# A change to a kernel

A Trainium2 kernel in raw Bass. Each change is traced through the code before it is run; then its result is given, and at the end why.

## The inputs

The reference program's inputs, by name, type and shape:

~~~text
x: float32 [64, 64, 128]
ctx_1024: float32 [64, 64, 128]
mask_BxS2_fk1: float32 [64, 64]
mask_BxS2_ik0: int32 [64, 64]
L0_xattn_Wq: float32 [128, 1024]
L0_xattn_Wk: float32 [128, 1024]
L0_xattn_Wv: float32 [128, 1024]
L0_xattn_Wo: float32 [1024, 128]
L0_ffn_rW1: float32 [128, 512]
L0_ffn_rb1: float32 [512]
L0_ffn_rW2: float32 [512, 512]
L0_ffn_rb2: float32 [512]
L0_ffn_rW3: float32 [512, 8]
L0_ffn_rb3: float32 [8]
L0_ffn_eW1: float32 [8, 128, 512]
L0_ffn_eb1: float32 [8, 512]
L0_ffn_eW2: float32 [8, 512, 128]
L0_ffn_eb2: float32 [8, 128]
L1_xattn_q_w: float32 [128, 128]
L1_xattn_q_b: float32 [128]
L1_xattn_k_w: float32 [128, 128]
L1_xattn_k_b: float32 [128]
L1_xattn_v_w: float32 [128, 128]
L1_xattn_v_b: float32 [128]
L1_ffn_kernel: bfloat16 [128, 128]
L1_ffn_input_scale: float32 [1]
L1_ffn_kernel_scale: float32 [1]
L1_ffn_bias: bfloat16 [128]
L2_xattn_Wq: float32 [128, 128]
L2_xattn_bq: float32 [128]
L2_xattn_Wk: float32 [128, 128]
L2_xattn_bk: float32 [128]
L2_xattn_Wv: float32 [128, 128]
L2_xattn_bv: float32 [128]
L2_xattn_Wo: float32 [128, 128]
L2_xattn_bo: float32 [128]
L2_ffn_router_w: float32 [8, 128]
L2_ffn_w1: float32 [8, 512, 128]
L2_ffn_b1: float32 [8, 512]
L2_ffn_w2: float32 [8, 128, 512]
L2_ffn_b2: float32 [8, 128]
L3_xattn_q_w: float32 [128, 128]
L3_xattn_q_b: float32 [128]
L3_xattn_k_w: float32 [128, 128]
L3_xattn_k_b: float32 [128]
L3_xattn_v_w: float32 [128, 128]
L3_xattn_v_b: float32 [128]
L3_xattn_o_w: float32 [128, 128]
L3_xattn_o_b: float32 [128]
L3_ffn_router_w: float32 [8, 128]
L3_ffn_experts_bias: float32 [8]
L3_ffn_w1: float32 [8, 128, 256]
L3_ffn_w3: float32 [8, 128, 256]
L3_ffn_w2: float32 [8, 256, 128]
L3_ffn_sw1: float32 [1, 128, 256]
L3_ffn_sw3: float32 [1, 128, 256]
L3_ffn_sw2: float32 [1, 256, 128]
~~~

## The kernel

This version passes the check below. Parts that the changes do not touch are left out, as marked.

~~~python
from contextlib import ExitStack
import numpy as np
import concourse.bass as bass
from concourse import mybir
F32 = mybir.dt.float32
F32R = mybir.dt.float32r
BF16 = mybir.dt.bfloat16
U32 = mybir.dt.uint32
I32 = mybir.dt.int32
ALU = mybir.AluOpType
ACT = mybir.ActivationFunctionType
AX = mybir.AxisListType.X
P = 128
# ... lines 14 to 22 left out
UTOK = UNIT * P
EXPERTS = 8
# ... lines 25 to 71 left out
    def inside(self, n):
        return self.i is not None or 0 <= self.off < n
# ... lines 74 to 79 left out
    first = (lag + unroll - 1) // unroll * unroll
# ... lines 81 to 90 left out
    at = u.at(k, c)
# ... lines 92 to 97 left out
        self.bank = [stack.enter_context(nc.psum_tensor(f"bank{n}", [P, 512], F32)) for n in range(8)]
# ... lines 99 to 128 left out
NEWTON_STEPS = 3
# ... lines 130 to 153 left out
def normalize(core, u, out, rstd, sem, k=1, c=0):
    at = u.at(k, c)
    one = slice(at, at + 1) if isinstance(at, int) else bass.ds(at, 1)
    ins = core.nc.vector.tensor_scalar(out, tile_of(core.x, u, k, c), core.mean[:, one], rstd[:, one],
                                       ALU.subtract, ALU.mult)
    if sem is not None:
        ins.then_inc(sem, 1)
def allocate(core, names, stack=None):
    for group in names:
        core.groups[group] = GROUPS[group]
        core.loaded[group] = core.sem("loaded_" + group)
        core.loads[group] = DMA_INC * len(GROUPS[group])
# ... lines 166 to 184 left out
QUARTERS = 4
def quarter_stats(core, dve, q):
    tiles = TILES // QUARTERS
    dve.wait_ge(core.loaded_x[q], DMA_INC)
    for t in range(q * tiles, (q + 1) * tiles):
        ins = core.nc.vector.bn_stats(core.stats[:, t], core.x[:, t])
# ... lines 191 to 193 left out
    core.loaded_x = [core.sem(f"loaded_x{q}") for q in range(QUARTERS)]
    tiles = TILES // QUARTERS
# ... lines 196 to 229 left out
        xhat = sb("xhat", [P, 2, P])
# ... lines 231 to 244 left out
        xhat_ready, xt_made, high_taken, low_taken = sem("xhat_ready"), sem("xt_made"), sem("high_taken"), sem("low_taken")
        q_made, q_taken, k_made, k_taken = sem("q_made"), sem("q_taken"), sem("k_made"), sem("k_taken")
        v_made, v_taken = sem("v_made"), sem("v_taken")
# ... lines 248 to 251 left out
        settled, tile_stats = sem("settled"), sem("tile_stats")
        s_bank, p_bank, t_bank, o_bank = core.bank[0:2], core.bank[2:4], core.bank[4:6], core.bank[6:8]
# ... lines 254 to 429 left out
                def project(bank, chunks, high, low, rows_high, rows_low, made):
                    for k, f in enumerate(chunks):
                        at, out = slice(f * P, f * P + P), bank[:, k * 2 * P:(k + 1) * 2 * P]
                        nc.tensor.matmul(out, high[:, at], rows_high[:], start=True, stop=False)
                        nc.tensor.matmul(out, low[:, at], rows_high[:], start=False, stop=False)
                        ins = nc.tensor.matmul(out, high[:, at], rows_low[:], start=False, stop=True)
                    ins.then_inc(made, 1)
# ... lines 437 to 520 left out
                            ins = nc.tensor.transpose(t_bank[0][:, t * P:(t + 1) * P], xhat[:, t], w["ident"][:])
# ... lines 522 to 526 left out
        core.nc.tensor.matmul(bank[:], core.w["route_lower"][:], moving, start=True, stop=True)
DUOS = TILES // 2
def duo_of(buffer, u):
    at = u.at(2, 0)
    span = slice(at, at + 2) if isinstance(at, int) else bass.ds(at, 2)
    return buffer[:, span, :]
def narrow_attention(core, name, over_keys, masked_keys, later=(), early=True):
# ... lines 534 to 546 left out
        xhat = [sb(f"xhat{n}", [P, 2, P]) for n in range(2)]
        x_t = sb("x_t", [P, 2 * P])
# ... lines 549 to 573 left out
        xhat_ready, xt_made, xt_taken = sem("xhat_ready"), sem("xt_made"), sem("xt_taken")
# ... lines 575 to 577 left out
        v_made, v_taken = sem("v_made"), sem("v_taken")
# ... lines 579 to 583 left out
        pt_bank = core.bank[4:6]
        p_bank = core.bank[6]
        h_bank = core.bank[7] if over_keys else core.bank[4]
# ... lines 587 to 705 left out
                def tops(u, banks):
                    for j in banks:
                        if j == 0:
                            dve.wait_ge(scored, u.at(1, 1))
                        nc.vector.tensor_reduce(top[:, j], s_bank[j][:].rearrange("p (n k) -> p n k", k=SEQ), AX, ALU.max
                                                ).then_inc(topped, 1)
# ... lines 712 to 888 left out
                        ins = nc.tensor.transpose(h_bank[:, t * P:(t + 1) * P], heads[:, t], w["ident"][:])
                    ins.then_inc(ht_made, 1)
                def x_back(u):
                    pe.wait_ge(xhat_ready, u.at(1, 1))
                    if u.past(2):
                        pe.wait_ge(v_taken, u.at(1, -1))
                    if u.past(1):
                        pe.wait_ge(qk_taken, u.at(2, 0))
                    for t in range(2):
                        ins = nc.tensor.transpose(p_bank[:, t * P:(t + 1) * P], xhat[u.parity][:, t], w["ident"][:])
                    ins.then_inc(xt_made, 1)
# ... lines 900 to 912 left out
                def outputs(u):
                    pe.wait_ge(ht_taken, u.at(1, 1))
                    if over_keys:
                        for t in range(2):
                            ins = nc.tensor.matmul(y_of(t), heads_t[:, t], w[name + "_wo"][:], start=True, stop=True)
                    else:
                        if u.past(1):
                            pe.wait_ge(added, u.at(1, 0))
                        terms = [(g, x) for g in range(2) for x in range(2)]
                        for t in range(2):
                            for n, (g, x) in enumerate(terms):
                                for b in range(2):
                                    ins = nc.tensor.matmul(y_bank[half(b), 256 + t * P:256 + (t + 1) * P],
                                                           heads_t[:, t, g, half(x)], rows_w[:, g, x, b],
                                                           start=(n == 0), stop=(n == len(terms) - 1))
                    ins.then_inc(made_y, 1)
                def project(u):
                    pe.wait_ge(xt_taken, u.at(1, 1))
                    pe.wait_ge(ctx_landed[u.off % 4], u.minus(u.off % 4).at(4, DMA_INC))
                    context = ctx[u.off % 4][:].rearrange(flat)
                    rows, cols = (x_t[:], context) if over_keys else (context, x_t[:])
                    nc.tensor.matmul(p_bank[:, 256:512], w[col_w][:], cols, start=True, stop=True)
                    nc.tensor.matmul(p_bank[:, 0:256], w[row_w][:], rows, start=True, stop=True).then_inc(projected, 1)
# ... lines 936 to 1017 left out
    at = u.at(UNIT, 0)
# ... lines 1019 to 1061 left out
        xt_made, xt_taken, made_y, y_cast = sem("xt_made"), sem("xt_taken"), sem("made_y"), sem("y_cast")
# ... lines 1063 to 1075 left out
                nc.vector.tensor_copy(ident_bf[:], w["ident"][:])
# ... lines 1077 to 1203 left out
BLOCKS = 2 * TILES + EXPERTS
# ... lines 1205 to 1209 left out
def sparse_experts(core, name, out=None):
# ... lines 1211 to 1222 left out
    with ExitStack() as stack:
# ... lines 1224 to 1226 left out
        xhat = [sb(f"xhat{n}", [P, UNIT, P]) for n in range(4)]
        logits_t = [sb(f"logits_t{n}", [P, P]) for n in range(2)]
        x_t = sb("x_t", [P, UNITS if gated else 2, UTOK])
        logits = sb("logits", [P, TILES, EXPERTS])
        match = sb("match", [P, TILES, EXPERTS])
        best = sb("best", [P, 2, TILES])
        first = sb("first", [P, TILES])
        one_hot = sb("one_hot", [P, 2, TILES, EXPERTS])
        chosen = sb("chosen", [P, TILES * EXPERTS], BF16)
        per_tile = sb("per_tile", [P, 2])
        before = sb("before", [P, 2, (TILES + 1) * EXPERTS], BF16)
# ... lines 1238 to 1241 left out
        ranks = sb("ranks", [P, TILES, EXPERTS])
        placed = sb("placed", [P, 2, TILES, EXPERTS])
# ... lines 1244 to 1254 left out
        dest, source = sb("dest", [P, BLOCKS], U32), sb("source", [P, BLOCKS], U32)
# ... lines 1256 to 1269 left out
        xt_made, xt_taken = sem("xt_made"), sem("xt_taken")
        lt_made, lt_taken, logits_made = sem("lt_made"), sem("lt_taken"), sem("logits_made")
        route, counted, ranked = sem("route"), sem("counted"), sem("ranked")
# ... lines 1273 to 1291 left out
        place = {b: n for n, (routed, b) in enumerate(order) if routed}
        items = lambda n: order[n] if 0 <= n < len(order) else None
        with nc.Block() as block:
# ... lines 1295 to 1334 left out
            def _(dve):
# ... lines 1336 to 1435 left out
                for n in range(len(order) + 2):
# ... lines 1437 to 1443 left out
                    if items(n - 2):
                        m = n - 2
                        routed, b = items(m)
# ... lines 1447 to 1481 left out
            def _(act):
                arrived(core, act, name, "route")
                def take_logits(u):
                    act.wait_ge(lt_made, u + 1)
                    if u >= 2:
                        act.wait_ge(logits_made, u - 1)
                    nc.scalar.copy(logits_t[u % 2][:], lt_bank[u % 2][:, 0:P]).then_inc(lt_taken, 1)
                for u in range(UNITS):
                    act.wait_ge(xt_made, u + 1)
                    if u >= 2 and not gated:
                        act.wait_ge(lt_made, u - 1)
                    nc.scalar.copy(x_t[:, u if gated else u % 2], core.bank[u % 2][:]).then_inc(xt_taken, 1)
# ... lines 1494 to 1505 left out
                def stage(b):
                    e = act.value_load(expert_of[0:1, b:b + 1], min_val=first_e, max_val=first_e + EXPERTS - 1)
                    if b >= STAGED:
                        act.wait_ge(y_taken, place[b - STAGED] + 1)
# ... lines 1510 to 1515 left out
                for n in range(len(order) + 1):
                    if items(n) and items(n)[0]:
                        b = items(n)[1]
                        act.wait_ge(turned, b + 1)
                        if b >= 2:
                            act.wait_ge(hid_made, place[b - 2] + 1)
                        nc.scalar.copy(xb_t[b % 2][:], turn_bank[b % 2][:, 0:P]).then_inc(turn_taken, 1)
                    if items(n - 1):
                        m = n - 1
                        routed, b = items(m)
# ... lines 1526 to 1549 left out
            def _(pe):
                arrived(core, pe, "ident", name, "route")
                def make_logits(u):
                    pe.wait_ge(xt_taken, u + 1)
                    if u >= 2:
                        pe.wait_ge(lt_taken, u - 1)
                    for t in range(UNIT):
                        ins = nc.tensor.matmul(lt_bank[u % 2][32 * t:32 * t + 32, 0:P], w[name + "_rw"][:],
                                               x_t[:, u if gated else u % 2, t * P:(t + 1) * P], start=True, stop=True)
                    ins.then_inc(lt_made, 1)
                def turn_logits(u):
                    pe.wait_ge(lt_taken, u + 1)
                    at = u % (UNITS // 2) * P
                    nc.tensor.transpose(logits_bank[2 * u // UNITS][:, at:at + P], logits_t[u % 2][:], w["ident"][:]).then_inc(logits_made, 1)
                for u in range(UNITS + 2):
                    if u < UNITS:
                        pe.wait_ge(xhat_ready, u + 1)
                        if u >= 2:
                            pe.wait_ge(xt_taken, u - 1)
                        for t in range(UNIT):
                            ins = nc.tensor.transpose(core.bank[u % 2][:, t * P:(t + 1) * P], xhat[u % 4][:, t], w["ident"][:])
                        ins.then_inc(xt_made, 1)
# ... lines 1572 to 1578 left out
                    ins = nc.tensor.matmul(rank_bank[:, 300 + c:301 + c], chosen[:, c * P:(c + 1) * P], w["route_ones"][:, 0:1],
                                           start=True, stop=True)
# ... lines 1581 to 1584 left out
                    nc.tensor.matmul(rank_bank[:, at], w["route_ones"][:], before[:, c, at], start=(c == 0), stop=False)
                nc.tensor.matmul(rank_bank[:, at], w["route_lower"][:], chosen[:], start=False, stop=True)
                at = slice(rank_cols, rank_cols + EXPERTS)
                for c in range(2):
                    ins = nc.tensor.matmul(rank_bank[:, at], w["route_ones"][:], before[:, c, at], start=(c == 0), stop=(c == 1))
                ins.then_inc(ranked, 1)
# ... lines 1591 to 1601 left out
                for n in range(len(order) + 2):
                    if items(n) and items(n)[0]:
# ... lines 1604 to 1607 left out
                        nc.tensor.transpose(turn_bank[b % 2][:, 0:P], x_rows[b % GATHERS][:], w["ident"][:]).then_inc(turned, 1)
                    if items(n - 1):
                        m = n - 1
                        routed, b = items(m)
# ... lines 1612 to 1624 left out
                    if items(n - 2):
                        m = n - 2
                        routed, b = items(m)
# ... lines 1628 to 1637 left out
QUAD = 4
# ... lines 1639 to 1641 left out
class Dispatch:
    def __init__(self, core, stack):
        sb = lambda n, shape, dt=F32: core.sb("moe3_" + n, shape, dt, stack)
        self.xhat = sb("xhat", [P, TILES, ROW])
        self.x_t = sb("x_t", [P, UNITS, UTOK])
        self.logits = [sb(f"logits{n}", [P, QUAD, EXPERTS]) for n in range(2)]
        self.match = sb("match", [P, QUAD, EXPERTS])
        self.best = sb("best", [P, 2, QUAD])
        self.first = sb("first", [P, QUAD])
        self.one_hot = [sb(f"one_hot{n}", [P, 2, QUAD, EXPERTS]) for n in range(2)]
        self.chosen = [sb(f"chosen{n}", [P, QUAD, EXPERTS], BF16) for n in range(2)]
        self.tally = sb("tally", [P, EXPERTS])
        self.seen = [sb(f"seen{n}", [P, EXPERTS], BF16) for n in range(2)]
        self.ranks = sb("ranks", [P, QUAD, EXPERTS])
        self.placed = sb("placed", [P, 2, QUAD, EXPERTS])
# ... lines 1657 to 1661 left out
        self.sent = [core.sem(f"moe3_sent{n}") for n in range(QUAD)]
        self.bumped = core.sem("moe3_bumped")
    def send(self, core, pool, g, k, after):
        nc = core.nc
        tiles = slice(QUAD * g, QUAD * g + QUAD)
        pool.wait_ge(self.slotted, g + 1)
        if k == 1:
            for t in range(QUAD):
                pool.wait_ge(self.sent[t], after * DMA_INC)
            nc.gpsimd.tensor_copy(self.xhat[:, tiles, P].bitcast(U32), core.w["route_dest"][:, 1, tiles]).then_inc(self.bumped, 1)
# ... lines 1672 to 1677 left out
def dispatching_attention(core, d):
# ... lines 1679 to 1684 left out
    with ExitStack() as stack:
# ... lines 1686 to 1689 left out
        xhat = [sb(f"xhat{n}", [P, 2, P]) for n in range(2)]
        x_t = sb("x_t", [P, 2 * P])
# ... lines 1692 to 1705 left out
        xhat_ready, xt_made, xt_taken = sem("xhat_ready"), sem("xt_made"), sem("xt_taken")
        projected, qk_taken, spread = sem("projected"), sem("qk_taken"), sem("spread")
        scored, topped, shifted, exped = sem("scored"), sem("topped"), sem("shifted"), sem("exped")
        v_made, v_taken = sem("v_made"), sem("v_taken")
# ... lines 1710 to 1714 left out
        quad_normed, row_ready, rt_made, rt_taken = sem("quad_normed"), sem("row_ready"), sem("rt_made"), sem("rt_taken")
        logits_made, logits_taken = sem("logits_made"), sem("logits_taken")
        chosen_made, ranked, rank_taken, seen_made = sem("chosen_made"), sem("ranked"), sem("rank_taken"), sem("seen_made")
# ... lines 1718 to 1724 stand in the diff
            @block.sync
            def _(sp):
# ... lines 1727 to 1731 left out
            def _(pool):
# ... lines 1733 to 1740 left out
                nc.gpsimd.memset(d.xhat[:, :, P:ROW], 0.0).then_inc(filled, 1)
                arrived(core, pool, "const", "dispatch")
                pool.wait_ge(filled, 1)
                nc.gpsimd.tensor_copy(d.xhat[:, :, P].bitcast(U32), w["route_dest"][:, 0]).then_inc(d.bumped, 1)
# ... lines 1745 to 1747 left out
                for s in range(STEPS_ALL):
# ... lines 1749 to 1756 left out
                    if inside(c):
                        if c >= 2:
# ... lines 1759 to 1766 stand in the diff
            @block.vector
            def _(dve):
# ... lines 1769 to 1775 left out
                def settled():
                    dve.wait_ge(pick_link, picks[0])
                def norm_part(g, part):
                    tiles = slice(QUAD * g, QUAD * g + QUAD)
# ... lines 1780 to 1808 left out
                    else:
                        nc.vector.scalar_tensor_tensor(d.shift[:, tiles], mean, -1.0, rstd, ALU.mult, ALU.mult).then_inc(quad_normed, 1)
                NORM_PARTS = 7 + 3 * NEWTON_STEPS
                def norm_parts(g, first, last):
                    if g in range(QUADS):
                        for part in range(first, last):
                            norm_part(g, part)
                def choose_part(g, part):
                    logits, one_hot = d.logits[g % 2], d.one_hot[g % 2]
# ... lines 1818 to 1820 left out
                    if part == 0 or part == 6:
                        if part == 0:
                            dve.wait_ge(logits_taken, 2 * g + 2)
# ... lines 1824 to 1834 left out
                    elif part == 5:
                        mark(nc.vector.scalar_tensor_tensor(logits[:], one_hot[:, 0], MASKED, logits[:], ALU.mult, ALU.add))
                    else:
                        nc.vector.tensor_tensor(d.apart[:, QUAD * g:QUAD * g + QUAD], d.best[:, 1], d.best[:, 0], ALU.subtract)
                        if g >= 2:
                            dve.wait_ge(ranked, g - 1)
                        nc.vector.tensor_tensor(d.chosen[g % 2][:], one_hot[:, 0], one_hot[:, 1], ALU.add).then_inc(chosen_made, 1)
                CHOOSE_PARTS = 12
                def choose_parts(g, first, last):
# ... lines 1844 to 1857 stand in the diff
                    dve.wait_ge(chosen_made, g + 1)
                    settled()
                    mark(nc.vector.tensor_reduce(d.tally[:], d.chosen[g % 2][:].rearrange("p t e -> p e t"), AX, ALU.add))
                    settled()
                    dve.wait_ge(seen_made, g + 1)
# ... lines 1863 to 1873 stand in the diff
                                                 ALU.mult))
                    settled()
                    mark(nc.vector.tensor_reduce(d.pos[:].rearrange("p k t -> p (k t)"), d.placed[:].rearrange("p k t e -> p (k t) e"),
                                                 AX, ALU.add))
                    settled()
                    nc.vector.tensor_copy(d.slot[:, :, QUAD * g:QUAD * g + QUAD], d.pos[:]).then_inc(d.slotted, 1)
                norm_scale(core, dve, FIRST_HALF)
                def shifts(tiles):
                    nc.vector.scalar_tensor_tensor(shift[:, tiles], core.mean[:, tiles], -1.0, core.rstd[:, tiles],
# ... lines 1883 to 1889 left out
                nc.vector.memset(d.seen[0][:], 0.0).then_inc(seen_made, 1)
                def tops(u, banks):
                    for j in banks:
                        if j == 0:
                            dve.wait_ge(scored, u + 1)
                        nc.vector.tensor_reduce(top[:, j], s_bank[j][:].rearrange("p (n k) -> p n k", k=SEQ), AX, ALU.max
                                                ).then_inc(topped, 1)
# ... lines 1897 to 1904 left out
                        ins.then_inc(shifted, 1)
                for s in range(STEPS_ALL):
# ... lines 1907 to 1968 stand in the diff
                act.wait_ge(norm_ready, 1)
                def row(u):
                    act.wait_ge(quad_normed, u // 2 + 1)
                    for t in range(2 * u, 2 * u + 2):
                        ins = nc.scalar.activation(d.xhat[:, t, 0:P], core.x[:, t], ACT.Identity, bias=d.shift[:, t:t + 1],
                                                   scale=core.rstd[:, t:t + 1])
                    ins.then_inc(row_ready, 1)
# ... lines 1976 to 1994 stand in the diff
                            if n == 0 and c >= 1:
                                act.wait_ge(headed, 2 * c - 1 + t)
                            nc.scalar.copy(probs_t[t][:, 4 * n:4 * n + 4].rearrange("p f q -> p (f q)"), pt_bank[n][:]
                                           ).then_inc(pt_taken, 1)
# ... lines 1999 to 2006 stand in the diff
                        nc.scalar.activation(col_t[p % 2][:], p_bank[:, 256:512], ACT.Identity, bias=w["attn3_bk"][:, 0:1]).then_inc(qk_taken, 1)
                        nc.scalar.activation(row_t[p % 2][:].rearrange(flat), p_bank[:, 0:256], ACT.Identity, bias=w["attn3_bq"][:, 0:1]
                                             ).then_inc(qk_taken, 1)
                    if inside(s):
                        if s >= 2:
                            act.wait_ge(xt_made, s - 1)
                        for t in range(2):
                            at = 2 * s + t
                            ins = nc.scalar.activation(xhat[s % 2][:, t], core.x[:, at], ACT.Identity, bias=shift[:, at:at + 1],
# ... lines 2016 to 2019 left out
                    if inside(b):
# ... lines 2021 to 2025 left out
                        for h2 in range(2):
                            rows = slice(SEQ * h2, SEQ * h2 + SEQ)
                            ins = nc.scalar.copy(v_bd[b % 2][rows, :, :, :, h2, 0:hd].rearrange("p t b f d -> p (t b f) d"),
                                                 p_bank[rows, 0:256].rearrange("p (n d) -> p n d", d=hd))
# ... lines 2030 to 2038 stand in the diff
                            part = probs[b % 2][:, t].rearrange("p h k -> p (h k)")
                            nc.scalar.activation(part, part, ACT.Exp, scale=scale).then_inc(exped, 1)
                row(14)
                row(15)
                take_rows(13, 14, 2)
            @block.tensor
            def _(pe):
                arrived(core, pe, "ident", name, "moe3", "route")
# ... lines 2047 to 2060 left out
                    ins.then_inc(scored, 1)
                def heads_back(u):
                    pe.wait_ge(normed, u + 1)
# ... lines 2064 to 2079 stand in the diff
                def probs_back(u, t):
                    pe.wait_ge(exped, 2 * u + 1 + t)
                    for n in range(2):
# ... lines 2083 to 2085 left out
                            pe.wait_ge(pt_taken, 4 * u - 1 + n)
                        for g in range(4):
                            f = 4 * n + g
# ... lines 2089 to 2096 stand in the diff
                def project(u):
                    pe.wait_ge(xt_taken, u + 1)
                    pe.wait_ge(ctx_landed[u % 4], (u // 4 + 1) * DMA_INC)
                    nc.tensor.matmul(p_bank[:, 256:512], w["attn3_wk"][:], ctx[u % 4][:].rearrange(flat), start=True, stop=True)
                    nc.tensor.matmul(p_bank[:, 0:256], w["attn3_wq"][:], x_t[:], start=True, stop=True).then_inc(projected, 1)
                def values(u):
# ... lines 2103 to 2110 stand in the diff
                                at = (2 * t + b) * SEQ
                                ins = nc.tensor.matmul(p_bank[half(h2), at:at + SEQ], ctx[u % 4][:, t, half(b)],
                                                       w["attn3_wv"][:, half(h2)], start=True, stop=True)
                    ins.then_inc(v_made, 1)
                def attend(u, t):
                    if t == 0:
                        pe.wait_ge(v_taken, u + 1)
                        if u >= 1:
                            pe.wait_ge(added, u)
                    for n in range(2):
                        pe.wait_ge(pt_taken, 4 * u + 2 * t + n + 1)
                        for g in range(4):
                            f = 4 * n + g
                            for b in range(2):
                                at = (t * PAIRS + f) * 2 * (hd + 1)
# ... lines 2126 to 2184 stand in the diff
                    if s == 2:
# ... lines 2186 to 2201 stand in the diff
    nc, w = core.nc, core.w
    name = "moe3"
# ... lines 2204 to 2210 left out
    with ExitStack() as stack:
# ... lines 2212 to 2244 left out
        place = {b: n for n, (routed, b) in enumerate(order) if routed}
        items = lambda n: order[n] if 0 <= n < len(order) else None
        with nc.Block() as block:
# ... lines 2248 to 2271 left out
            def _(pool):
# ... lines 2273 to 2276 left out
                for b in range(BLOCKS):
                    pool.wait_ge(landed[b % LOADS], (b // LOADS + 1) * DMA_INC)
                    pool.wait_ge(y_taken, place[b] + 1)
# ... lines 2280 to 2283 left out
            def _(dve):
# ... lines 2285 to 2290 left out
                def finish(m):
                    routed, b = items(m)
# ... lines 2293 to 2345 left out
            def _(act):
                nc.scalar.activation(lean[:], d.apart[:], ACT.Tanh, scale=0.5).then_inc(leaned, 1)
                def stage(b):
                    e = act.value_load(known_at[0:1, 0, b:b + 1], min_val=first_e, max_val=first_e + EXPERTS - 1)
                    if b >= STAGED:
                        act.wait_ge(y_taken, place[b - STAGED] + 1)
                    nc.scalar.copy(staged[b % STAGED][:], w["moe3_pack"][:, bass.ds(e, 1), :].rearrange("p a c -> p (a c)")
                                   ).then_inc(staged_w, 1)
                for n in range(len(order) + 1):
                    if items(n) and items(n)[0]:
                        b = items(n)[1]
                        act.wait_ge(turned, b + 1)
                        if b >= 2:
                            act.wait_ge(hid_made, place[b - 2] + 1)
                        nc.scalar.copy(xb_t[b % 2][:], turn_bank[b % 2][:, 0:P]).then_inc(turn_taken, 1)
# ... lines 2361 to 2381 left out
            def _(pe):
                nc.tensor.matmul(count_bank[:, 0:EXPERTS], w["route_ones"][:], d.seen[QUADS % 2][:], start=True, stop=True).then_inc(counted, 1)
# ... lines 2384 to 2386 left out
                        ins = nc.tensor.matmul(spell_bank[0:1, k * P:(k + 1) * P], place_of[:, k:k + 1], w["ident"][:], start=True, stop=True)
                    ins.then_inc(spelled, 1)
                for n in range(len(order) + 2):
                    if items(n) and items(n)[0]:
# ... lines 2391 to 2396 left out
                        nc.tensor.transpose(turn_bank[b % 2][:, 0:P], x_rows[b % LOADS][:, 0:P], w["ident"][:]).then_inc(turned, 1)
                    if items(n - 1):
                        m = n - 1
                        routed, b = items(m)
# ... lines 2401 to 2415 left out
                    if items(n - 2):
                        m = n - 2
                        routed, b = items(m)
# ... lines 2419 to 2429 left out
        self.ring, self.at = ring, {}
# ... lines 2431 to 2452 left out
    def add(self, name, key, count, first=0):
# ... lines 2454 to 2470 left out
def capacity_experts(core):
# ... lines 2472 to 2476 left out
    with ExitStack() as stack:
        sb = lambda n, shape, dt=F32: core.sb(f"moe0_{n}", shape, dt, stack)
        sem = lambda n: core.stage_sem(f"moe0_{n}")
        xhat = [sb(f"xhat{n}", [P, UNIT, P]) for n in range(3)]
# ... lines 2481 to 2491 left out
        chosen = sb("chosen", [P, UNIT, EXPERTS])
# ... lines 2493 to 2507 left out
        lt_made, lt_taken, logits_made = sem("lt_made"), sem("lt_taken"), sem("logits_made")
        route, squashed, placed = sem("route"), sem("squashed"), sem("placed")
        outs_made, outs_taken, unit_stats_made = sem("outs_made"), sem("outs_taken"), sem("unit_stats_made")
        settled = sem("settled")
# ... lines 2512 to 2514 left out
        with nc.Block() as block:
# ... lines 2516 to 2536 left out
            def _(dve):
# ... lines 2538 to 2556 left out
                def outputs(pair):
                    g, e = 2 * pair // EXPERTS, 2 * pair % EXPERTS
                    dve.wait_ge(outs_made, pair + 1)
                    if g >= 2 and e == 0:
                        last = GROUP * (g - 1) - 1
                        dve.wait_ge(made[uses.bank("output", last, 1)], uses.past("output", last, 1))
                    nc.vector.tensor_tensor(
                        slots_y[g % 2][:, :, e:e + 2].rearrange("p t e s -> p e t s"),
                        out_banks[pair % 2][:, 0:2 * GCOLS].rearrange("p (e t s) -> p e t s", e=2, s=SLOTS),
                        w["moe0_b2"][:, e:e + 2].unsqueeze(2).unsqueeze(2).to_broadcast([P, 2, GROUP * UNIT, SLOTS]),
                        ALU.add).then_inc(outs_taken, 1)
# ... lines 2568 to 2575 left out
                def choose(u):
                    logits = small[:, 0:UNIT * EXPERTS].rearrange("p (t e) -> p t e", t=UNIT)
# ... lines 2578 to 2776 left out
                            ins = nc.tensor.transpose(t_bank[:, t * P:t * P + P], xhat[s % 3][:, t], w["ident"][:])
# ... lines 2778 to 2814 left out
                        nc.tensor.matmul(small[:, 0:UNIT * EXPERTS], w["earlier"][:], chosen[:].rearrange("p t e -> p (t e)"),
                                         start=True, stop=True).then_inc(placed, 1)
# ... lines 2817 to 2858 left out
        core = Core(nc, stack, args)
        small = ["const", "attn1", "moe_const", "route", "dispatch", "fp8", "attn2", "attn3"]
        allocate(core, ["ident"] + small)
        core.rows, core.cleared = nc.dram_tensor("moe3_rows", (SLOT_SPACE, ROW), F32).ap(), core.sem("moe3_cleared")
# ... lines 2863 to 2930 left out
    earlier = (token[:, None] // SEQ == token[None, :] // SEQ) & (token[:, None] < token[None, :])
# ... lines 2932 to 2987 left out
~~~

## The check

Each version is built for the chip and then run in the instruction-level simulator with its race detector on. The run must end, and the outputs must be finite and agree with the reference within bounds. A version can fail by a data race, a semaphore race, a deadlock, NaN or inf, wrong values, a read of memory that it has not written, or a refusal by the build. The simulator fills memory that was never written with NaN and refuses most reads of bytes that still belong to an earlier tile.

## Change 1, to the kernel above

~~~diff
--- before.py
+++ after.py
@@ -1718,7 +1718,9 @@
         s_bank, pt_bank, p_bank, h_bank = core.bank[0:4], core.bank[4:6], core.bank[6], core.bank[7]
         y_of = lambda t: h_bank[:, 256 + t * P:256 + (t + 1) * P]
         row_of = lambda v: v.rearrange("p (t e) -> p t e", e=EXPERTS)
-        rank_of = row_of(p_bank[:, 64:64 + QUAD * EXPERTS])
+        LOGITS_AT, RANKS_AT = 288, 320
+        small_bank = lambda late: pt_bank[0] if late else h_bank
+        rank_of = lambda late: row_of(small_bank(late)[:, RANKS_AT:RANKS_AT + QUAD * EXPERTS])
         inside = lambda u: 0 <= u < DUOS
         pair = lambda buffer, u: buffer[:, 2 * u:2 * u + 2]
         with nc.Block() as block:
@@ -1759,8 +1761,8 @@
                             pool.wait_ge(added, c - 1)
                         nc.gpsimd.tensor_tensor(based[c % 2][:], pair(core.x, c), constant[:].unsqueeze(1).to_broadcast([P, 2, P]),
                                                 ALU.add).then_inc(based_ready, 1)
-                    if s >= 9 and (s - 9) // 2 < 5:
-                        g, k = (s - 9) // 2, (s - 9) % 2
+                    if s >= 10:
+                        g, k = (s - 10) // 2, s % 2
                         d.send(core, pool, g, k, 2 * g + 1)
                 d.send(core, pool, 5, 0, None)
                 d.send(core, pool, 5, 1, 11)
@@ -1844,14 +1846,12 @@
                     if g in range(QUADS):
                         for part in range(first, last):
                             choose_part(g, part)
-                def take_logits(n, tiles, at, ranks_made=0):
+                def take_logits(n, tiles, at, late):
                     dve.wait_ge(logits_made, n + 1)
-                    if ranks_made >= 1:
-                        dve.wait_ge(ranked, ranks_made)
                     g, t = at // QUAD, at % QUAD
                     if g >= 2:
                         dve.wait_ge(chosen_made, g - 1)
-                    nc.vector.tensor_tensor(d.logits[g % 2][:, t:t + tiles], row_of(p_bank[:, 0:tiles * EXPERTS]),
+                    nc.vector.tensor_tensor(d.logits[g % 2][:, t:t + tiles], row_of(small_bank(late)[:, LOGITS_AT:LOGITS_AT + tiles * EXPERTS]),
                                             w["moe3_rb"][:].unsqueeze(1).to_broadcast([P, tiles, EXPERTS]), ALU.add
                                             ).then_inc(logits_taken, tiles // 2)
                 def tally(g):
@@ -1863,11 +1863,11 @@
                     if g >= 1:
                         dve.wait_ge(ranked, g)
                     nc.vector.tensor_tensor(d.seen[(g + 1) % 2][:], d.seen[g % 2][:], d.tally[:], ALU.add).then_inc(seen_made, 1)
-                def place(g):
+                def place(g, late):
                     one_hot = d.one_hot[g % 2]
                     dve.wait_ge(ranked, g + 1)
                     settled()
-                    nc.vector.tensor_tensor(d.ranks[:], rank_of, w["route_region"][:].unsqueeze(1).to_broadcast([P, QUAD, EXPERTS]),
+                    nc.vector.tensor_tensor(d.ranks[:], rank_of(late), w["route_region"][:].unsqueeze(1).to_broadcast([P, QUAD, EXPERTS]),
                                             ALU.add).then_inc(rank_taken, 1)
                     dve.wait_ge(rank_taken, g + 1)
                     mark(nc.vector.tensor_tensor(d.placed[:], one_hot[:], d.ranks[:].unsqueeze(1).to_broadcast([P, 2, QUAD, EXPERTS]),
@@ -1907,62 +1907,78 @@
                     f, b = s - 4, s - 2
                     norming = (s - 5) // 2 if s % 2 == 1 else None
                     spilled = (s - 6) // 2 if s % 2 == 0 else None
-                    choosing = (s - 8) // 2 if s % 2 == 0 else 6 if s == 19 else None
+                    choosing = (s - 9) // 2 if s % 2 == 1 else None
                     if inside(f):
                         pv = h_bank[:, 0:2 * HEADS * (hd + 1)].rearrange("p (n d) -> p n d", d=hd + 1)
                         dve.wait_ge(headed, 2 * f + 2)
+                        if s >= 8:
+                            dve.wait_ge(logits_made, s - 7)
+                        if s >= 10:
+                            dve.wait_ge(ranked, (s - 8) // 2)
                         nc.vector.reciprocal(inverse[:], pv[:, :, hd]).then_inc(inverted, 1)
                         dve.wait_ge(inverted, f + 1)
                         nc.vector.tensor_tensor(
                             heads[:].rearrange("p t (h d) -> p (t h) d", d=hd), pv[:, :, 0:hd],
                             inverse[:].unsqueeze(2).to_broadcast([P, 2 * HEADS, hd]), ALU.mult).then_inc(normed, 1)
-                    norm_parts(spilled, 11, 13)
+                    if s >= 8:
+                        take_logits(s - 8, 2, 2 * (s - 8), False)
+                    if s >= 10 and s % 2 == 0:
+                        place((s - 10) // 2, False)
+                    choose_parts(choosing, 0, 1)
+                    norm_parts(spilled, 7, 9)
                     if inside(b):
                         tops(b, (0,))
-                    norm_parts(spilled, 13, 14)
+                    choose_parts(choosing, 1, 3)
+                    norm_parts(spilled, 9, 11)
                     if inside(b):
                         tops(b, (1,))
-                    norm_parts(spilled, 14, 15)
-                    norm_parts(spilled, 15, NORM_PARTS)
-                    if 0 <= s - 7 < 12:
-                        take_logits(s - 7, 2, 2 * (s - 7), max(s - 7, 0) // 2)
-                    if s == 19:
-                        take_logits(12, 4, 24, 6)
-                    if s >= 9 and s % 2 == 1:
-                        place((s - 9) // 2)
-                    choose_parts(choosing, 0, 1)
+                    choose_parts(choosing, 3, 5)
+                    norm_parts(spilled, 11, 13)
                     if inside(f):
                         dve.wait_ge(made_y, f + 1)
                         dve.wait_ge(based_ready, f + 1)
                         nc.vector.tensor_tensor(pair(core.x, f).rearrange(flat), h_bank[:, 256:512], based[f % 2][:].rearrange(flat),
                                                 ALU.add).then_inc(added, 1)
-                        choose_parts(choosing, 1, 2)
+                        choose_parts(choosing, 5, 6)
+                        norm_parts(spilled, 13, 14)
                         dve.wait_ge(added, f + 1)
                         nc.vector.bn_stats(core.stats[:, 2 * f], core.x[:, 2 * f])
                         nc.vector.bn_stats(core.stats[:, 2 * f + 1], core.x[:, 2 * f + 1]).then_inc(duo_stats_made, 1)
                     else:
-                        choose_parts(choosing, 1, 2)
+                        choose_parts(choosing, 5, 6)
+                        norm_parts(spilled, 13, 14)
+                    choose_parts(choosing, 6, 7)
+                    norm_parts(spilled, 14, 15)
+                    if inside(b):
+                        tops(b, (2,))
+                    choose_parts(choosing, 7, 9)
+                    norm_parts(spilled, 15, NORM_PARTS)
                     norm_parts(norming, 0, 1)
-                    choose_parts(choosing, 2, 3)
-                    for j in (2, 3):
-                        if inside(b):
-                            tops(b, (j,))
-                        norm_parts(norming, 2 * j - 3, 2 * j - 1)
-                        choose_parts(choosing, 2 * j - 1, 2 * j + 1)
+                    if inside(b):
+                        tops(b, (3,))
+                    choose_parts(choosing, 9, 11)
+                    norm_parts(norming, 1, 2)
                     for j in range(4):
                         if inside(b):
                             shift_down(b, j)
+                        if j == 0:
+                            choose_parts(choosing, 11, 12)
                         if j < 3:
-                            norm_parts(norming, 5 + 2 * j, 7 + 2 * j)
-                            choose_parts(choosing, (7, 9, 11)[j], (9, 11, 12)[j])
+                            norm_parts(norming, 2 + j, 3 + j)
+                    norm_parts(norming, 5, 7)
                     if choosing in range(QUADS):
                         tally(choosing)
-                norm_parts(7, 11, NORM_PARTS)
-                place(6)
-                take_logits(13, 4, 28)
+                norm_parts(7, 7, NORM_PARTS)
+                dve.wait_ge(ranked, 6)
+                take_logits(12, 4, 24, True)
+                place(5, True)
+                choose_parts(6, 0, CHOOSE_PARTS)
+                tally(6)
+                place(6, True)
+                take_logits(13, 4, 28, True)
                 choose_parts(7, 0, CHOOSE_PARTS)
                 tally(7)
-                place(7)
+                place(7, True)
             @block.scalar
             def _(act):
                 arrived(core, act, name)
@@ -1976,19 +1992,17 @@
                 def take_rows(n, first, count):
                     act.wait_ge(rt_made, n + 1)
                     at = first % 2 * 2 * P
-                    source = p_bank[:, 256:512] if count == 1 else p_bank[:]
-                    nc.scalar.copy(d.x_t[:, first // 2, at:at + 2 * P * count], source).then_inc(rt_taken, 1)
+                    nc.scalar.copy(d.x_t[:, first // 2, at:at + 2 * P * count], pt_bank[1][:, 0:2 * P * count]).then_inc(rt_taken, 1)
                 for s in range(STEPS_ALL):
                     f, c, b, p = s - 4, s - 3, s - 2, s - 1
                     if s == 3:
                         act.wait_ge(norm_ready, 2)
-                    if 0 <= s - 7 < 12:
-                        take_rows(s - 7, s - 7, 1)
-                    if s == 19:
-                        take_rows(12, 12, 2)
                     if inside(f):
                         act.wait_ge(ht_made, f + 1)
                         nc.scalar.copy(heads_t[:].rearrange(flat), h_bank[:, 0:256]).then_inc(ht_taken, 1)
+                    if inside(p):
+                        act.wait_ge(xt_made, p + 1)
+                        nc.scalar.copy(x_t[:], p_bank[:, 0:256]).then_inc(xt_taken, 1)
                     def take_probs(t):
                         for n in range(2):
                             act.wait_ge(pt_made, 4 * c + 2 * t + n + 1)
@@ -1999,8 +2013,6 @@
                     if inside(c):
                         take_probs(0)
                     if inside(p):
-                        act.wait_ge(xt_made, p + 1)
-                        nc.scalar.copy(x_t[:], p_bank[:, 0:256]).then_inc(xt_taken, 1)
                         act.wait_ge(projected, p + 1)
                         if p >= 2:
                             act.wait_ge(scored, p - 1)
@@ -2030,9 +2042,11 @@
                         ins.then_inc(v_taken, 1)
                     if 0 <= s - 6 < 12:
                         row(s - 6)
+                        take_rows(s - 6, s - 6, 1)
                     if s == 18:
                         row(12)
                         row(13)
+                        take_rows(12, 12, 2)
                     if inside(b):
                         act.wait_ge(shifted, b + 1)
                         for t in range(2):
@@ -2064,16 +2078,12 @@
                     for t in range(2):
                         ins = nc.tensor.transpose(h_bank[:, t * P:(t + 1) * P], heads[:, t], w["ident"][:])
                     ins.then_inc(ht_made, 1)
-                def x_back(u, routed, placed):
+                def x_back(u):
                     pe.wait_ge(xhat_ready, u + 1)
                     if u >= 2:
                         pe.wait_ge(v_taken, u - 1)
                     if u >= 1:
                         pe.wait_ge(qk_taken, 2 * u)
-                    if routed >= 1:
-                        pe.wait_ge(logits_taken, routed)
-                    if placed >= 1:
-                        pe.wait_ge(rank_taken, placed)
                     for t in range(2):
                         ins = nc.tensor.transpose(p_bank[:, t * P:(t + 1) * P], xhat[u % 2][:, t], w["ident"][:])
                     ins.then_inc(xt_made, 1)
@@ -2089,8 +2099,12 @@
                             ins = nc.tensor.transpose(pt_bank[n][:, g * P:g * P + P],
                                                       probs[u % 2][:, t, 2 * f:2 * f + 2].rearrange("p h k -> p (h k)"), w["ident"][:])
                         ins.then_inc(pt_made, 1)
-                def outputs(u):
+                def outputs(u, routed, placed):
                     pe.wait_ge(ht_taken, u + 1)
+                    if routed >= 1:
+                        pe.wait_ge(logits_taken, routed)
+                    if placed >= 1:
+                        pe.wait_ge(rank_taken, placed)
                     for t in range(2):
                         ins = nc.tensor.matmul(y_of(t), heads_t[:, t], w["attn3_wo"][:], start=True, stop=True)
                     ins.then_inc(made_y, 1)
@@ -2103,8 +2117,6 @@
                     pe.wait_ge(qk_taken, min(2 * u + 4, 2 * DUOS))
                     if u == DUOS - 1:
                         pe.wait_ge(v_taken, u)
-                        pe.wait_ge(logits_taken, 11)
-                        pe.wait_ge(rank_taken, 5)
                     for t in range(2):
                         for b in range(2):
                             for h2 in range(2):
@@ -2126,59 +2138,45 @@
                                 ins = nc.tensor.matmul(h_bank[half(b), at:at + 2 * (hd + 1)], probs_t[t][:, f, half(b)],
                                                        v_bd[u % 2][:, t, b, f].rearrange("p h d -> p (h d)"), start=True, stop=True)
                     ins.then_inc(headed, 1)
-                def rows_back(u, at, routed, placed, values_taken):
+                def rows_back(u, at):
                     pe.wait_ge(row_ready, u + 1)
-                    pe.wait_ge(v_taken, values_taken)
-                    if routed >= 1:
-                        pe.wait_ge(logits_taken, routed)
-                    if placed >= 1:
-                        pe.wait_ge(rank_taken, placed)
                     for t in range(2):
-                        ins = nc.tensor.transpose(p_bank[:, at + t * P:at + t * P + P], d.xhat[:, 2 * u + t, 0:P], w["ident"][:])
+                        ins = nc.tensor.transpose(pt_bank[1][:, at + t * P:at + t * P + P], d.xhat[:, 2 * u + t, 0:P], w["ident"][:])
                     return ins
-                def make_logits(n, first, count):
+                def make_logits(n, first, count, late):
                     pe.wait_ge(rt_taken, n + 1)
                     for t in range(2 * count):
-                        at = first % 2 * 2 * P + t * P
-                        ins = nc.tensor.matmul(p_bank[:, t * EXPERTS:(t + 1) * EXPERTS], d.x_t[:, first // 2, at:at + P],
+                        at, to = first % 2 * 2 * P + t * P, LOGITS_AT + t * EXPERTS
+                        ins = nc.tensor.matmul(small_bank(late)[:, to:to + EXPERTS], d.x_t[:, first // 2, at:at + P],
                                                w["moe3_rw"][:, 0:EXPERTS], start=True, stop=True)
                     ins.then_inc(logits_made, 1)
-                def rank(g):
+                def rank(g, late):
                     pe.wait_ge(chosen_made, g + 1)
                     pe.wait_ge(seen_made, g + 1)
-                    chosen, seen = d.chosen[g % 2], d.seen[g % 2]
-                    nc.tensor.matmul(rank_of, w["route_lower"][:], chosen[:], start=True, stop=False)
+                    chosen, seen, out = d.chosen[g % 2], d.seen[g % 2], rank_of(late)
+                    nc.tensor.matmul(out, w["route_lower"][:], chosen[:], start=True, stop=False)
                     for t in range(1, QUAD):
-                        nc.tensor.matmul(rank_of[:, t:QUAD], w["route_ones"][:], chosen[:, 0:QUAD - t], start=False, stop=False)
-                    nc.tensor.matmul(rank_of, w["route_ones"][:], seen[:].unsqueeze(1).to_broadcast([P, QUAD, EXPERTS]),
+                        nc.tensor.matmul(out[:, t:QUAD], w["route_ones"][:], chosen[:, 0:QUAD - t], start=False, stop=False)
+                    nc.tensor.matmul(out, w["route_ones"][:], seen[:].unsqueeze(1).to_broadcast([P, QUAD, EXPERTS]),
                                      start=False, stop=True).then_inc(ranked, 1)
                 for s in range(STEPS_ALL):
                     f, c, b, p = s - 4, s - 3, s - 2, s - 1
-                    routed = min(max(s - 6, 0), 12)
-                    placed = max((s - 7) // 2, 0)
                     if inside(b):
                         scores(b)
                     if inside(f):
                         heads_back(f)
+                    if inside(p):
+                        x_back(p)
                     if inside(c):
                         probs_back(c, 0)
-                    if 0 <= s - 7 < 12:
-                        make_logits(s - 7, s - 7, 1)
-                    if s == 19:
-                        make_logits(12, 12, 2)
-                    if s >= 9 and s % 2 == 1:
-                        rank((s - 9) // 2)
                     if inside(f):
-                        outputs(f)
+                        outputs(f, max(s - 7, 0), max((s - 8) // 2, 0))
                     if inside(p):
-                        x_back(p, routed, placed)
+                        project(p)
                     if s == 1:
                         keep_warm(core, s_bank[3], 4)
                     if inside(c):
                         attend(c, 0)
-                    if inside(p):
-                        project(p)
-                    if inside(c):
                         probs_back(c, 1)
                     if inside(b):
                         values(b)
@@ -2186,16 +2184,26 @@
                         keep_warm(core, core.bank[5], 4)
                     if inside(c):
                         attend(c, 1)
+                    if 0 <= s - 7 < 12:
+                        make_logits(s - 7, s - 7, 1, False)
+                    if s >= 9 and s % 2 == 1 and s < 19:
+                        rank((s - 9) // 2, False)
                     if 0 <= s - 6 < 12:
-                        rows_back(s - 6, 256, routed, placed, min(s - 1, DUOS)).then_inc(rt_made, 1)
+                        rows_back(s - 6, 0).then_inc(rt_made, 1)
                     if s == 18:
-                        rows_back(12, 0, routed, placed, DUOS)
-                        rows_back(13, 256, routed, placed, DUOS).then_inc(rt_made, 1)
-                rank(6)
-                rows_back(14, 0, 14, 7, DUOS)
-                rows_back(15, 256, 14, 7, DUOS).then_inc(rt_made, 1)
-                make_logits(13, 14, 2)
-                rank(7)
+                        rows_back(12, 0)
+                        rows_back(13, 256).then_inc(rt_made, 1)
+                make_logits(12, 12, 2, True)
+                rank(5, True)
+                rows_back(14, 0)
+                rows_back(15, 256).then_inc(rt_made, 1)
+                pe.wait_ge(logits_taken, 14)
+                pe.wait_ge(rank_taken, 6)
+                rank(6, True)
+                pe.wait_ge(rank_taken, 7)
+                make_logits(13, 14, 2, True)
+                pe.wait_ge(logits_taken, 16)
+                rank(7, True)
 SHARED_FIRST = 16
 LOADS = 16
 def dispatched_experts(core, d, out):
~~~

### Trace

1. The diff, hunk by hunk.
 - 1718: `rank_of` moves from `p_bank` columns 64.. to columns 320..351 of `small_bank(late)`: bank 7 (`h_bank`) or bank 4 (`pt_bank[0]`). Logits go to columns 288...
 - 1759: pool `send` starts at s >= 10, with k = s % 2.
 - 1844, 1863: `take_logits` and `place` take `late`; the `ranked` wait leaves `take_logits`.
 - 1907: DVE order; new waits on `logits_made` and `ranked` before reading `pv`; new tail.
 - 1976 to 2030: ACT `take_rows` reads `pt_bank[1]` (bank 5), right after `row`; x_t copy earlier.
 - 2064 to 2186: PE: `x_back` and `values` lose waits, `outputs` gains them, row transposes go to bank 5, logits and ranks to bank 7, then bank 4 late.

2. Column layout in bank 7. Heads transposes use 0:256. `attend` writes `at = (t * PAIRS + f) * 2 * (hd + 1)`. With f in 0..7, PAIRS is 8, so there are 16 heads over P=128 and hd = 8, giving 2*16*9 = 288 columns, 0:288. `y_of` uses 256:512. Logits occupy 288:304 (count 1, two tiles of 8) or 288:320 (count 2); ranks 320:352. Logits and ranks overlap only `y`, not `pv`. All are within 512.

3. PE order in step s: scores(b), heads_back(f), x_back(p), probs_back(c,0), outputs(f), project(p), attend(c,0), probs_back(c,1), values(b), attend(c,1), make_logits(s-7), rank, rows_back(s-6). DUOS: row(14), row(15) are the last duos, so 16. STEPS_ALL: f = s-4 reaches 15 at s = 19, so the loop is taken as s = 0..19 (`s == 19` was the old last step; the old tail `rank(6)` fits).

4. Does make_logits at step s overwrite `y` before DVE reads it? `y` of f = s-4 is read by `added`, count s-3. attend(c,0) with c = s-3 waits `added >= u` = s-3 for t == 0, so inside c, i.e. s <= 18, the y read is complete. At s = 19, c = 16 is out, but the `0 <= s - 7 < 12` limit ends at s = 18, and `s < 19` excludes rank. Closed by `pe.wait_ge(added, u)`.

5. Is bank 7 shared by PE writes and DVE reads at once? PE: attend(c,1), make_logits(s-7), rank run consecutively. DVE at step s+1 waits `headed >= 2f+2`, then `logits_made >= (s+1)-7`, which is n+1 for n = s-7: n+1 = s-6. Match. `ranked >= (s'-8)//2` at s' = s+1: at s' = 10, 1, and rank(0) ran at s = 9. At s' = 11: (3)//2 = 1, at s' = 12: 2, rank(1) at s = 11. Match. At s' = 9, no rank yet. At s' = 8 `logits_made >= 1`, make_logits(0) at s = 7. Good. At s' = 19, ranked >= 5; rank(4) ran at s = 17. Good.
 Next PE write of bank 7 after this: heads_back(f) of the same step waits `normed >= u+1`, which follows the pv reads. But DVE `take_logits` then `place` read bank 7 columns 288:352 while heads_back transposes into the same bank, columns 0:256. That is a PE write next to a DVE read of the same bank × quadrant, which the Trainium skill's PSUM page calls a collision whether or not the columns are disjoint.

6. Question: does anything order heads_back(f) against `take_logits(s-8)` at step s?
 DVE: reciprocal, multiply `.then_inc(normed, 1)`, then `take_logits` reading `h_bank[:, 288:304]`, `place` reading `h_bank[:, 320:352]`.
 PE: scores(b), heads_back: `pe.wait_ge(normed, u + 1)` then (left-out lines 2064 on, one or two) transposes into `h_bank[:, t*P:...]`. The waits for `logits_taken` and `rank_taken` stand only in `outputs`: `pe.wait_ge(logits_taken, routed)`, routed = s-7. So the transposes may run with `take_logits` in flight, unless the left-out line 2063 waits; its arguments show no routed count. 7. Correction to step 6: nothing is hidden. `def heads_back(u):` and `pe.wait_ge(normed, u + 1)` are followed directly by line 2064, `for t in range(2):` in the diff. So `normed` is heads_back's own only wait. An indirect order is sought: scores(b), ahead of it in step s, is tied to the previous DVE step's reads, not to take_logits of step s. `outputs` comes later in PE program order.
 First trip, s = 8: f = 4. DVE passes `logits_made >= 1`, issues the multiply (normed = 5), then take_logits(0), whose own wait `logits_made >= 1` is already met; `g >= 2` is false. PE meets `normed >= 5` and issues transposes into bank 7. Both start from the same event. Middle trip, s = 12: take_logits(4) and place(1) follow normed = 9, with heads_back(8) released by the same count. Last trip, s = 19: take_logits(11) against heads_back(15). The hazard repeats in each of these twelve steps.

8. ACT side of the same bank. `nc.scalar.copy(heads_t..., h_bank[:, 0:256])` waits only `ht_made`, so its read may also meet DVE's `place` read of bank 7. The PSUM page counts read against read by two engines as a collision too.

9. Bank 5 reuse. rows_back(s-6) follows attend(c,1), whose `pt_taken` wait covers ACT's reads. The next probs_back(c,0) into `pt_bank[1]` waits `exped >= 2u+1`; ACT issues that exp after `take_rows` in the same step, and ScalarE is strict FIFO. At s = 18, b is out, but no probs_back follows at s = 19; rows 14 and 15 come after make_logits(12)'s `rt_taken >= 13`. Closed.

10. Deadlock check. ACT's `take_rows(s-6)` waits for PE's end of step s; PE there needs `pt_taken` and `v_taken`, which ACT gave before it, and rank's `chosen_made`, from DVE `choose_parts(choosing, 11, 12)`. For g = (s-9)/2, choose waits `logits_taken >= 2g+2 = s-7`, reached by take_logits(s-8) in that step. `row(s-6)` needs quad_normed (s-6)//2+1; the spilled parts of the even step supply it before DVE needs anything later from ACT. No cycle is found in printed lines.

11. Part counts. NORM_PARTS = 16: 0..7 in the odd step, 7..16 in the next even step; quad 7 finishes at `norm_parts(7, 7, NORM_PARTS)`. Choose parts 0..12 are consecutive. choosing runs 0..5 at s = 9..19; 6 and 7 are in the tail. Complete.

12. Tail and `outputs`. logits_taken totals 12 + 2 = 14, matching `pe.wait_ge(logits_taken, 14)`; rank_taken 6 matches place(0..4) and place(5, True). `outputs` at s = 10 waits logits_taken 3 and rank_taken 1, from take_logits(2) and place(0), both before DVE's wait on `made_y`. In bank 4, make_logits(13) waits rank_taken 7 and rank(7) waits logits_taken 16, so PE writes are kept apart from reads of other columns. Late writes to bank 4 follow attend(15,1). Closed.

13. p_bank without the old waits. x_back(p) still waits v_taken s-2 and qk_taken; logits and rows no longer use bank 6. values(15) waits qk_taken 32 and v_taken 15. Closed. Sends: s = 10..19 gives g = 0..4 with k = 0, 1, and place(g) runs in step 2g+10, raising `slotted`.

14. Weighing. Counts, parts and values hold. The one open place is bank 7: `take_logits` and `place` come after the `normed` increment, while PE's heads_back needs only that increment, and the protecting waits stand later, in `outputs`. Columns are disjoint, so no value is overwritten, but the bank and all quadrants are shared. The forecast is a PSUM bank conflict, first possible at s = 8 between take_logits(0) and heads_back(4).

Verdict before the run: it fails with a data race (chance of passing: 14 in 100).

### Result

The version failed with a data race.

~~~text
PsumBankConflict: PSUM bank conflict (core 0): PE WRITE(bank7) and the earlier DVE READ(bank7) both use PSUM bank 7, partitions 0-31, and nothing orders them: the earlier instruction is DVE instruction #2000 and engine PE is only synchronized with DVE instructions through #1999.
Prior Instruction I-16764 : DVE TensorTensor wait:S[attn3_logits_made]>=1 out=[dt.float32@moe3_logits0_set:[[32, 128], [1, 16]]] in=[dt.float32@bank7_set+288:[[512, 128], [1, 16]], dt.float32@moe3_rb_sb_set:[[8, 128], [0, 2], [1, 8]]] op=AluOpType.add  update:S[attn3_logits_taken]++1
Current Instruction I-18792 :  PE Matmult wait:S[attn3_normed]>=5 out=[dt.float32@bank7_set:[[512, 128], [1, 128]]] in=[dt.float32@ident_sb_set:[[128, 128], [1, 128]], dt.float32@attn3_heads_set:[[256, 128], [1, 128]]] start_tensor_calc=True stop_tensor_calc=True is_transpose=True tile_size=(128, 128) tile_position=(0, 0) 
~~~

## Trying a fix

Step 7 found it: DVE #2000 is `take_logits(0)` reading `bank7_set+288`; `normed` >= 5 orders PE's transpose only through DVE #1999. `heads_back` must itself wait for `logits_taken` and `rank_taken`; this also closes `place` and step 8's ACT read, since `ht_made` follows.

~~~diff
--- before.py
+++ after.py
@@ -2076,4 +2076,8 @@
                 def heads_back(u):
                     pe.wait_ge(normed, u + 1)
+                    if u >= 4:
+                        pe.wait_ge(logits_taken, u - 3)
+                    if u >= 6:
+                        pe.wait_ge(rank_taken, (u - 4) // 2)
                     for t in range(2):
                         ins = nc.tensor.transpose(h_bank[:, t * P:(t + 1) * P], heads[:, t], w["ident"][:])
~~~

With u = s - 4 the counts equal those in `outputs`: s - 7 and (s - 8) // 2. Both increments come right after `normed` on DVE, whose waits there are met before `normed`, so PE waiting for them should close no cycle. The last trip, u = 15, asks 12 and 5, which are reached. The remaining risk is a second conflict in left-out lines, in bank 4 or bank 5. Chance of passing: 85 in 100.

The patched version passed the check.

The run confirms that `heads_back` lacked order behind the DVE's bank 7 reads; it was not made on a chip. The patch cures the fault, and the waits in `outputs` become redundant. In PE program order `x_back` and `probs_back(c, 0)` of the step now also come after the two reads, though they write other banks. Raising `normed` only after both reads should also order them. "whose waits there are met before `normed`" needs a word: `settled()` and the `chosen_made` wait come after it in the code, resting on the DVE's own earlier instructions, which an earlier step's `tally` already waited for; for `settled()` that is inferred, because the body of `mark` is left out.

## Why change 1 failed

The deciding rule, in the Trainium skill's PSUM page and in the message, is that bank and quadrant count, not columns. Before the change the logits and ranks sat in `p_bank`, where `x_back`, `rows_back` and the last `values` waited on `logits_taken` and `rank_taken`.

A chip would be harmed when the accesses overlap: the PSUM page gives a `PSUM_COLLISION` error and mostly wrong data for the colliding reader. No chip run is printed.

The trace in hindsight. The forecast was right, and by the real cause; step 7 decided it. Step 6 is false in two phrases: "(left-out lines 2064 on, one or two)" and "unless the left-out line 2063 waits". The `normed` wait is printed, and the diff prints `for t in range(2):` right after it; step 7 corrects this. Its phrase "stand only in `outputs`" holds for the PE's loop alone: the tail also waits for both counts. Step 7's remark that `scores(b)` is tied to the previous step's reads rested on left-out lines, though the message confirms the missing order. Step 8's second fault, ACT's `heads_t` copy beside the DVE's bank 7 reads, is real in the failing version but was not reported; the patched version lacks it, because that copy waits for transposes that now follow both reads. The pass also fits the closures of steps 9 to 13 in the simulator.

To carry over. When small results move into a PSUM bank that other engines also use, check that the next access by another engine to the same bank and quadrant, read or write, is ordered after each new read, even at disjoint columns. A wait on that engine, at the access or before it, for an increment raised by the read or by a later compute instruction of the reading engine gives that order; a wait placed only before a later access does not.
